# A change to a kernel

A Trainium2 kernel in raw Bass. Each change is traced through the code before it is run; then its result is given, and at the end why.

## The inputs

From the reference program:

~~~python
kernel_name = 'mk_macaron_d1_jaxref_r4_77d11f'
_drawn_inputs = setup_inputs
def setup_inputs(seed: int=0):
    np.random.seed(seed)
    _w = jnp.asarray
    def _L0_attn_setup():
        import jax, jax.numpy as jnp
        import numpy as np
        D_MODEL = 512
        N_HEAD = 16
        HEAD_DIM = D_MODEL // N_HEAD
        SCALE = 1.0 / HEAD_DIM ** 0.5
        key = jax.random.key(seed)
        kx, kq, kk, kv, ko = jax.random.split(key, 5)
        std = 1.0 / np.sqrt(D_MODEL)
        return {'x': jax.random.normal(kx, (2, 512, D_MODEL), dtype=jnp.float32), 'w_q': jax.random.normal(kq, (D_MODEL, D_MODEL), dtype=jnp.float32) * std, 'w_k': jax.random.normal(kk, (D_MODEL, D_MODEL), dtype=jnp.float32) * std, 'w_v': jax.random.normal(kv, (D_MODEL, D_MODEL), dtype=jnp.float32) * std, 'w_o': jax.random.normal(ko, (D_MODEL, D_MODEL), dtype=jnp.float32) * std}
    _L0_attn_in = _L0_attn_setup()
    def _L0_ffn_setup():
        import jax, jax.numpy as jnp
        import numpy as np
        @jax.custom_vjp
        def ste_sign(x):
            return jnp.sign(x)
        def _ste_fwd(x):
            return (jnp.sign(x), None)
        def _ste_bwd(_, g):
            return (g,)
        ste_sign.defvjp(_ste_fwd, _ste_bwd)
        D_MODEL = 512
        D_HIDDEN = 2048
        key = jax.random.key(seed)
        k_x, k_up, k_dn = jax.random.split(key, 3)
        x = jax.random.normal(k_x, (2, 512, D_MODEL), dtype=jnp.float32)
        up_weight = jax.random.normal(k_up, (D_HIDDEN, D_MODEL), dtype=jnp.float32) * 0.02
        down_weight = jax.random.normal(k_dn, (D_MODEL, D_HIDDEN), dtype=jnp.float32) * 0.02
        up_scale = jnp.ones((D_HIDDEN,), dtype=jnp.float32)
        down_scale = jnp.ones((D_MODEL,), dtype=jnp.float32)
        output_scale = jnp.ones((1,), dtype=jnp.float32)
        return {'x': x, 'up_weight': up_weight, 'down_weight': down_weight, 'up_scale': up_scale, 'down_scale': down_scale, 'output_scale': output_scale}
    _L0_ffn_in = _L0_ffn_setup()
    _d = {'L0_attn_x': _L0_attn_in['x'], 'L0_attn_w_q': _L0_attn_in['w_q'], 'L0_attn_w_k': _L0_attn_in['w_k'], 'L0_attn_w_v': _L0_attn_in['w_v'], 'L0_attn_w_o': _L0_attn_in['w_o'], 'L0_ffn_up_weight': _L0_ffn_in['up_weight'], 'L0_ffn_down_weight': _L0_ffn_in['down_weight'], 'L0_ffn_up_scale': _L0_ffn_in['up_scale'], 'L0_ffn_down_scale': _L0_ffn_in['down_scale'], 'L0_ffn_output_scale': _L0_ffn_in['output_scale']}
    _x0 = _d['L0_attn_x']
    _d['L0_attn_x'] = jax.random.normal(jax.random.fold_in(jax.random.key(seed), 1), (2, 2048, 512), dtype=_x0.dtype)
    del _x0
    return _d
def setup_inputs(seed=0):
    import zlib
    import numpy as np
    out = dict(_drawn_inputs(seed))
    spreads = {'L0_ffn_up_scale': (1.0, 0.2), 'L0_ffn_down_scale': (1.0, 0.2)}
    factors = {'L0_attn_w_q': 8.0, 'L0_attn_w_k': 8.0, 'L0_attn_w_v': 8.0, 'L0_attn_w_o': 8.0}
    for name, (base, spread) in spreads.items():
        noise = np.random.default_rng([zlib.crc32(name.encode()), seed]).standard_normal(out[name].shape)
        drawn = base * np.exp(spread * noise) if base else spread * noise
        out[name] = jnp.asarray(drawn.astype(out[name].dtype))
    for name, factor in factors.items():
        out[name] = (out[name] * factor).astype(out[name].dtype)
    return out
~~~

## The kernel

This version passes the check below. Parts that the changes do not touch are left out, as marked.

~~~python
import concourse.bass as bass
from concourse import mybir
from contextlib import ExitStack
F32 = mybir.dt.float32
F32R = mybir.dt.float32r
ALU = mybir.AluOpType
ACT = mybir.ActivationFunctionType
AX = mybir.AxisListType
P = 128
BATCH, SEQ, D, HID = 2, 2048, 512, 2048
TOK = BATCH * SEQ
HEADS, HD = 16, 32
SCALE = 1.0 / HD ** 0.5
EPS = 1e-5
CH = 512
NCH = TOK // CH
DT = D // P
HT = HID // P
KT = SEQ // P
QC = SEQ // CH
NH = BATCH * HEADS
# ... lines 22 to 26 left out
HALF = (slice(0, DT // 2), slice(DT // 2, DT))
class Norm:
    def __init__(self, nc, ctx, tag, ones_mean):
        def sb(n, shape, dt=F32):
            return ctx.enter_context(nc.sbuf_tensor(f"{tag}_{n}", shape, dt))
        self.nc, self.ones = nc, ones_mean
        self.pair = sb("pair", [P, 2, CH])
        self.sum = sb("sum", [P, CH])
        self.sum_hi, self.sum_lo = sb("sum_hi", [P, CH], F32R), sb("sum_lo", [P, CH], F32R)
        self.var, self.std = sb("var", [P, CH]), sb("std", [P, CH])
        self.inv, self.tmp = sb("inv", [P, CH]), sb("tmp", [P, CH])
        self.cent = sb("cent", [P, DT, CH])
        self.work = sb("work", [P, DT, CH])
        self.mean_ps = ctx.enter_context(nc.psum_tensor(f"{tag}_mean", [P, CH], F32))
        self.var_ps = ctx.enter_context(nc.psum_tensor(f"{tag}_varps", [P, CH], F32))
# ... lines 42 to 44 left out
    def vector(self, dve, k, m, x, lo, hi):
# ... lines 46 to 48 left out
        if k == 0:
            ins = nc.vector.tensor_tensor(self.pair[:], x[:, 0:2, :], x[:, 2:4, :], ALU.add)
        elif k == 1:
            ins = nc.vector.tensor_tensor(self.sum[:], self.pair[:, 0, :], self.pair[:, 1, :], ALU.add)
        elif k == 2:
            ins = nc.vector.tensor_copy(self.sum_hi[:], self.sum[:])
        elif k == 3:
            ins = nc.vector.tensor_tensor(self.sum_lo[:], self.sum[:], f32(self.sum_hi[:]), ALU.subtract)
        elif k == 4:
            dve.wait_ge(self.pe, m * 2 + 1)
            mean = self.mean_ps[:].unsqueeze(1).to_broadcast([P, DT, CH])
            ins = nc.vector.tensor_tensor(self.cent[:], x, mean, ALU.subtract)
        elif k == 5:
            dve.wait_ge(self.act, m * NA + 1)
            ins = nc.vector.tensor_tensor(self.pair[:], self.work[:, 0:2, :], self.work[:, 2:4, :], ALU.add)
        elif k == 6:
            ins = nc.vector.tensor_tensor(self.sum[:], self.pair[:, 0, :], self.pair[:, 1, :], ALU.add)
        elif k == 7:
            ins = nc.vector.tensor_copy(self.sum_hi[:], self.sum[:])
        elif k == 8:
            ins = nc.vector.tensor_tensor(self.sum_lo[:], self.sum[:], f32(self.sum_hi[:]), ALU.subtract)
        elif k == 9:
            dve.wait_ge(self.pe, m * 2 + 2)
            ins = nc.vector.tensor_scalar(self.var[:], self.var_ps[:], EPS, None, ALU.add)
        elif k == 10:
            dve.wait_ge(self.act, m * NA + 2)
            ins = nc.vector.reciprocal(self.inv[:], self.std[:])
        elif k == 11:
            ins = nc.vector.scalar_tensor_tensor(self.tmp[:], self.var[:], -0.5, self.inv[:], ALU.mult, ALU.mult)
        elif k == 12:
            ins = nc.vector.tensor_tensor(self.tmp[:], self.tmp[:], self.inv[:], ALU.mult)
        elif k == 13:
            ins = nc.vector.scalar_tensor_tensor(self.inv[:], self.tmp[:], 1.5, self.inv[:], ALU.add, ALU.mult)
        elif k in (14, 15):
            h = HALF[k - 14]
            inv = self.inv[:].unsqueeze(1).to_broadcast([P, DT // 2, CH])
            ins = nc.vector.tensor_tensor(self.work[:, h, :], self.cent[:, h, :], inv, ALU.mult)
        else:
            h = HALF[k - 16]
            dve.wait_ge(self.act, m * NA + k - 13)
            ins = nc.vector.tensor_tensor(lo[:, h, :], self.work[:, h, :], f32(hi[:, h, :]), ALU.subtract)
        ins.then_inc(self.dve, 1)
    def scalar(self, act, k, m, hi):
        nc = self.nc
        act.wait_ge(self.dve, m * NV + (5, 10, 15, 16)[k])
        if k == 0:
            ins = nc.scalar.activation(self.work[:], self.cent[:], ACT.Square)
        elif k == 1:
            ins = nc.scalar.activation(self.std[:], self.var[:], ACT.Sqrt)
        else:
            h = HALF[k - 2]
            ins = nc.scalar.activation(hi[:, h, :], self.work[:, h, :], ACT.Copy)
        ins.then_inc(self.act, 1)
# ... lines 102 to 107 left out
class Stream:
    def __init__(self, nc, ctx, tag, ones_mean):
        def sb(n, dt=F32):
            return ctx.enter_context(nc.sbuf_tensor(f"{tag}_{n}", [P, DT, CH], dt))
        self.x = [sb(f"x{i}") for i in range(2)]
        self.out = sb("out")
        self.hi = [sb(f"hi{i}", F32R) for i in range(2)]
        self.lo = [sb(f"lo{i}", F32R) for i in range(2)]
# ... lines 116 to 124 left out
class Signs:
    def __init__(self, nc, ctx, tag, up_raw, down_raw, stages):
        self.nc, self.up_raw, self.down_raw, self.stages = nc, up_raw, down_raw, stages
        self.up = ctx.enter_context(nc.sbuf_tensor(f"{tag}_up_w", [P, DT, HID], F32R))
        self.down = ctx.enter_context(nc.sbuf_tensor(f"{tag}_down_w", [P, HT, D], F32R))
# ... lines 130 to 140 left out
        dst = self.up[:, q, :] if q < 4 else self.down[:, 4 * (q - 4):4 * (q - 3), :].rearrange("p a b -> p (a b)")
        self.nc.scalar.activation(dst, self.stage(q), ACT.Sign).then_inc(self.made, 1)
class HeadOut:
    def __init__(self, nc, ctx, att, sums_scr, inv_all):
        def sb(n, shape):
            return ctx.enter_context(nc.sbuf_tensor(f"head_{n}", shape, F32))
        self.nc, self.att, self.sums_scr, self.inv_all = nc, att, sums_scr, inv_all
        self.raw, self.total = sb("raw", [P, CH]), sb("total", [P, CH])
        self.tot_t, self.inv_t = sb("tot_t", [P, KT]), sb("inv_t", [P, KT])
        self.out_copied = ctx.enter_context(nc.semaphore("head_out_copied"))
        self.sums_copied = ctx.enter_context(nc.semaphore("head_sums_copied"))
        self.out_stored = ctx.enter_context(nc.semaphore("head_out_stored"))
        self.sums_moved = ctx.enter_context(nc.semaphore("head_sums_moved"))
        self.inv_stored = ctx.enter_context(nc.semaphore("head_inv_stored"))
        self.divided = ctx.enter_context(nc.semaphore("head_divided"))
    def copy_out(self, act, H, o_ps):
        if not isinstance(H, int) or H > 0:
            act.wait_ge(self.out_stored, 16 * QC * H)
        self.nc.scalar.activation(self.raw[:], o_ps[:], ACT.Copy).then_inc(self.out_copied, 1)
# ... lines 160 to 166 stand in the diff
            eng.dma_start(self.att[bass.ds(row, HD), bass.ds(col + c * CH, CH)], self.raw[c * HD:(c + 1) * HD, :]).then_inc(self.out_stored, 16)
    def move_sums(self, eng, H, head, col):
        eng.wait_ge(self.sums_copied, H + 1)
        eng.dma_start(self.sums_scr[:, :], self.total[0:P:HD, :]).then_inc(self.sums_moved, 16)
        eng.wait_ge(self.sums_moved, 32 * H + 16)
        if not isinstance(H, int) or H > 0:
            eng.wait_ge(self.divided, H)
        eng.dma_start(self.tot_t[:], self.sums_scr.rearrange("a (b c) -> (a b) c", c=KT)).then_inc(self.sums_moved, 16)
        eng.wait_ge(self.divided, H + 1)
        eng.dma_start(self.inv_all[bass.ds(head, 1), bass.ds(col, SEQ)].rearrange("a (b c) -> (a b) c", c=KT),
                      self.inv_t[:]).then_inc(self.inv_stored, 16)
    def invert(self, dve, H):
        dve.wait_ge(self.sums_moved, 32 * H + 32)
        if not isinstance(H, int) or H > 0:
            dve.wait_ge(self.inv_stored, 16 * H)
        self.nc.vector.reciprocal(self.inv_t[:], self.tot_t[:]).then_inc(self.divided, 1)
OP_LOADS = 16 * (1 + P // HD)
class OProj:
    def __init__(self, nc, ctx, st, att, wo, inv_all):
        self.nc, self.st, self.att, self.wo, self.inv_all = nc, st, att, wo, inv_all
        self.inv_b = ctx.enter_context(nc.sbuf_tensor("op_inv_b", [P, DT, CH], F32))
# ... lines 188 to 193 left out
    def bank(self, t):
        return (self.st.norm.mean_ps, self.st.norm.var_ps)[t % 2]
    def load(self, sp, m):
        sp.dma_start(self.st.norm.cent[:], chunk(self.att, m)).then_inc(self.loaded, 16)
        if not isinstance(m, int) or m > 0:
            sp.wait_ge(self.scaled, m)
        per = P // HD
        for i in range(per):
            src = self.inv_all[i::per, bass.ds(m * CH, CH)]
            sp.dma_start(self.inv_b[i * HD:(i + 1) * HD, :, :],
                         src.unsqueeze(0).to_broadcast([HD, DT, CH])).then_inc(self.loaded, 16)
# ... lines 205 to 207 left out
    def split_hi(self, act, m, j):
        act.wait_ge(self.scaled, m + 1)
        self.nc.scalar.activation(self.st.hi[j][:], self.st.norm.cent[:], ACT.Copy).then_inc(self.hi_done, 1)
# ... lines 211 to 214 left out
    def product(self, pe, m, j, t):
# ... lines 216 to 220 left out
        for dt in range(DT):
            for p, q in PARTS3:
                ins = self.nc.tensor.matmul(self.bank(t)[:], self.wo[p][:, dt, t * P:(t + 1) * P], parts[q][:, dt, :],
                                            start=(dt == 0 and (p, q) == (0, 0)),
                                            stop=(dt == DT - 1 and (p, q) == (1, 0)))
        ins.then_inc(self.ready, 1)
    def add(self, dve, m, j, t):
        dve.wait_ge(self.ready, DT * m + t + 1)
        x = self.st.x[j][:, t, :]
        self.nc.vector.tensor_tensor(x, self.bank(t)[:], x, ALU.add).then_inc(self.added, 1)
def chunk(ap, n):
    return ap[:, :, bass.ds(n * CH, CH)]
def ffn_phase(nc, tag, st, signs, x_in, x_out, next_in, vecs, qkv_stage=None, oproj=None):
    with ExitStack() as ctx:
        def sb(n, shape, dt=F32):
            return ctx.enter_context(nc.sbuf_tensor(f"{tag}_{n}", shape, dt))
        def ps(n):
            return ctx.enter_context(nc.psum_tensor(f"{tag}_{n}", [P, CH], F32))
        def sem(n):
            return ctx.enter_context(nc.semaphore(f"{tag}_{n}"))
        RING, RAW = 4, 2
        hid_hi, hid_lo = sb("hid_hi", [P, RING, CH], F32R), sb("hid_lo", [P, RING, CH], F32R)
        hid = sb("hid", [P, RAW, CH])
        norm, x, parts = st.norm, st.x, (st.hi, st.lo)
        up_ps = [ps(f"up{i}") for i in range(2)]
        down_ps = [ps(f"down{i}") for i in range(DT)]
        up_ready = sem("up_ready")
        up_read = sem("up_read")
        hid_ready = sem("hid_ready")
        hid_used = sem("hid_used")
        down_read = sem("down_read")
# ... lines 252 to 265 left out
        with nc.Block() as block:
# ... lines 267 to 270 left out
            def ahead(last, j):
                return next_in is not None or not (last and j)
            @block.sync
            def _(sp):
                sp.sem_inc(out_stored, 16)
# ... lines 276 to 285 left out
                if qkv_stage:
                    for w, raw in enumerate(qkv_stage["raw"]):
                        sp.dma_start(qkv_stage["buf"][:, w], raw).then_inc(qkv_stage["loaded"], 16)
                def pair(cp, last):
                    for j in range(2):
                        n = 2 * cp + j
                        if oproj and not last:
# ... lines 293 to 295 left out
                        if not last:
                            st.load(sp, j, x_in, n + 2)
                        elif j == 0 and next_in is not None:
# ... lines 299 to 305 left out
            def _(dve):
                dve.sem_inc(hid_ready, RAW)
                dve.sem_inc(down_read, 1)
# ... lines 309 to 312 left out
                if oproj:
                    for t in range(DT):
                        oproj.add(dve, 0, 0, t)
# ... lines 316 to 321 left out
                def pair(cp, last):
                    for j in range(2):
                        n = 2 * cp + j
                        for ht in range(HT):
# ... lines 326 to 328 left out
                            if ahead(last, j):
                                if ht == ADD_AT:
                                    dve.wait_ge(st.loaded[1 - j], 16 * (cp + j) + 16)
                                if oproj and ADD_AT <= ht < ADD_AT + DT:
                                    oproj.add(dve, n + 1, 1 - j, ht - ADD_AT)
# ... lines 334 to 337 left out
                        if oproj and not last:
# ... lines 339 to 342 left out
                        for dt in range(DT):
                            ins = nc.vector.scalar_tensor_tensor(st.out[:, dt, :], down_ps[dt][:], vecs["down"][:, dt:dt + 1],
                                                                 x[j][:, dt, :], ALU.mult, ALU.add)
                        ins.then_inc(down_read, 1)
                pairs(dve, pair)
            @block.scalar
            def _(act):
                act.sem_inc(up_read, 2)
# ... lines 351 to 353 left out
                for k, upto in enumerate((2, 3, 5, 5) if oproj else (1, 3, 5, 5)):
# ... lines 355 to 380 left out
            def _(pe):
                pe.sem_inc(hid_used, RING)
# ... lines 383 to 388 left out
                def pair(cp, last):
                    for j in range(2):
                        n = 2 * cp + j
                        pe.wait_ge(norm.dve, NV * (n + 1))
                        for ht in range(HT + LAG):
                            if ht < HT:
                                pe.wait_ge(up_read, n * HT + ht + 1)
                                for dt in range(DT):
                                    for i, part in enumerate(parts):
                                        ins = nc.tensor.matmul(up_ps[ht % 2][:], signs.up[:, dt, ht * P:(ht + 1) * P],
                                                               part[j][:, dt, :], start=(dt == 0 and i == 0),
                                                               stop=(dt == DT - 1 and i == 1))
                                ins.then_inc(up_ready, 1)
                            if oproj and ADD_AT <= ht < ADD_AT + DT and ahead(last, j):
                                oproj.product(pe, n + 1, 1 - j, ht - ADD_AT)
                            if ht in PE_AT and not oproj and ahead(last, j):
                                norm.tensor(pe, PE_AT[ht], n + 1)
                            h = ht - LAG
                            if h >= 0:
# ... lines 408 to 412 left out
                                for dt in range(DT):
                                    for i, part in enumerate((hid_hi, hid_lo)):
                                        ins = nc.tensor.matmul(down_ps[dt][:], signs.down[:, h, dt * P:(dt + 1) * P],
                                                               part[:, h % RING, :], start=(h == 0 and i == 0),
                                                               stop=(h == HT - 1 and i == 1))
                                ins.then_inc(hid_used, 1)
                            if ht in PE_AT and oproj and ahead(last, j):
                                norm.tensor(pe, PE_AT[ht], n + 1)
                pairs(pe, pair)
def qkv_phase(nc, st, x_in, m0, l0, w_st, w_loaded, qk_parts, v_scr):
    with ExitStack() as ctx:
        def sb(n, shape, dt=F32):
            return ctx.enter_context(nc.sbuf_tensor(f"qkv_{n}", shape, dt))
        def sem(n):
            return ctx.enter_context(nc.semaphore(f"qkv_{n}"))
        w_hi, w_lo = sb("w_hi", [P, 3, DT, D], F32R), sb("w_lo", [P, 3, DT, D], F32R)
        norm, xh, xl = st.norm, st.hi, st.lo
        RING = 4
        o_hi, o_lo = sb("o_hi", [P, RING, CH], F32R), sb("o_lo", [P, RING, CH], F32R)
        o_v = sb("o_v", [P, RING, CH])
        out_ps = [ctx.enter_context(nc.psum_tensor(f"qkv_o{i}", [P, CH], F32)) for i in range(RING)]
        w_rounded, w_split = sem("w_rounded"), sem("w_split")
        out_ready = sem("out_ready")
        act_read = sem("act_read")
        out_read = sem("out_read")
        stored = [sem(f"stored{i}") for i in range(RING)]
        NT = 12
        PER = 80
        W_PARTS = [(slice(None), 0, slice(None), slice(i * P, (i + 1) * P)) for i in range(DT)] + [(slice(None), w) for w in (1, 2)]
        BEFORE = (16, 48, 80)
        with nc.Block() as block:
            @block.sync
            def _(sp):
                for s in range(RING):
                    sp.sem_inc(stored[s], 16)
# ... lines 448 to 450 left out
                def pair(cp, last):
                    for j in range(2):
                        n = 2 * cp + j
                        if not last:
                            sp.wait_ge(norm.dve, NV * (n + 1 + m0))
                            st.load(sp, j, x_in, n + 2)
                        for t in range(NT):
                            sp.wait_ge(out_read, RING + n * NT + t + 1)
                            s = t % RING
                            if t < 8:
                                rows = slice((t % 4) * P, (t % 4 + 1) * P)
                                for part, src in ((0, o_hi), (1, o_lo)):
                                    dst = qk_parts[t // 4][part][rows, bass.ds(n * CH, CH)]
                                    sp.dma_start(dst, f32(src[:, s, :])).then_inc(stored[s], 16)
                            else:
                                sp.dma_start(v_scr[bass.ds(n * CH + (t - 8) * P, P), :], o_v[:, s, :]).then_inc(stored[s], 16)
# ... lines 467 to 475 left out
            def _(dve):
                dve.sem_inc(out_read, RING)
                for i, part in enumerate(W_PARTS):
                    dve.wait_ge(w_rounded, i + 1)
                    nc.vector.tensor_tensor(w_lo[part], w_st[part], f32(w_hi[part]), ALU.subtract).then_inc(w_split, 1)
                def pair(cp, last):
                    for j in range(2):
                        n = 2 * cp + j
                        if not (last and j):
# ... lines 485 to 487 left out
                        for t in range(NT):
# ... lines 489 to 497 left out
                            if not (last and j):
# ... lines 499 to 504 left out
            def _(act):
                act.wait_ge(w_loaded, 48)
                for part in W_PARTS:
                    nc.scalar.activation(w_hi[part], w_st[part], ACT.Copy).then_inc(w_rounded, 1)
                def pair(cp, last):
                    for j in range(2):
                        n = 2 * cp + j
                        for t in range(NT):
                            s = t % RING
                            if t < 8:
                                act.wait_ge(stored[s], n * PER + BEFORE[t // 4])
                                act.wait_ge(out_ready, n * NT + t + 1)
                                nc.scalar.activation(o_hi[:, s, :], out_ps[s][:], ACT.Copy).then_inc(act_read, 1)
                            if not (last and j):
# ... lines 519 to 524 left out
            def _(pe):
                w = (w_hi, w_lo)
                def pair(cp, last):
                    for j in range(2):
# ... lines 529 to 531 left out
                        for t in range(NT):
# ... lines 533 to 536 left out
                            for dt in range(DT):
                                for a, b in PARTS3:
# ... lines 539 to 542 left out
                                    ins = nc.tensor.matmul(out_ps[t % RING][:], left, right,
                                                           start=(dt == 0 and (a, b) == (0, 0)),
                                                           stop=(dt == DT - 1 and (a, b) == (1, 0)))
                            ins.then_inc(out_ready, 1)
                            if t in PE_AT and not (last and j):
                                norm.tensor(pe, PE_AT[t], n + 1 + m0)
                with pe.Fori(0, NCH // 2 - 1) as cp:
                    pair(cp, False)
                pair(NCH // 2 - 1, True)
def bank_order(units, banks, second):
    ages, bank = list(range(banks)), []
    for i in range(units):
        b = ages.pop(1 if i in second else 0)
        ages.append(b)
        bank.append(b)
    assert ages == list(range(banks))
    last = {b: u - units for u, b in enumerate(bank)}
    freed = []
    for i, b in enumerate(bank):
        freed.append(last[b] + 1)
        last[b] = i
    return bank, freed
def attention_phase(nc, qk_parts, v_scr, head_out, ident, ones_sum, wo_raw, wo):
    NB = 4
    KQ, KM = 3 * HD, 3 * HD + 2
# ... lines 568 to 583 stand in the diff
        def ps(n):
            return ctx.enter_context(nc.psum_tensor(f"att_{n}", [P, CH], F32))
        def sem(n):
            return ctx.enter_context(nc.semaphore(f"att_{n}"))
        q_st = [sb(f"q{i}", [P, SEQ], F32R) for i in range(NB)]
        k_st = [sb(f"k{i}", [P, SEQ], F32R) for i in range(NB)]
# ... lines 590 to 601 stand in the diff
        neg_dve, neg_pe = sem("neg_dve"), sem("neg_pe")
# ... lines 603 to 612 stand in the diff
        with nc.Block() as block:
            def groups(eng, body):
                body(0, True, False)
                with eng.Fori(1, NH // NB - 1) as g:
                    body(g, False, False)
                body(NH // NB - 1, False, True)
            @block.sync
            def _(sp):
                def load(b, row, col):
                    for which, st in ((0, q_st[b]), (1, k_st[b])):
                        for i, part in enumerate(((0, 0, 1), (0, 1, 0))[which]):
                            sp.dma_start(f32(st[i * HD:(i + 1) * HD, :]),
                                         qk_parts[which][part][bass.ds(row, HD), bass.ds(col, SEQ)]).then_inc(loaded[b], 16)
                    sp.dma_start(v_st[b][:], v_scr[bass.ds(col, SEQ), bass.ds(row, HD)].rearrange("(t p) d -> p t d", p=P)
                                 ).then_inc(loaded[b], 16)
                def max_rows(b, H):
                    for r, rows in enumerate((neg_hi, neg_lo)):
                        sp.wait_ge(neg_dve, NEG * H + 2 + r)
                        sp.dma_start(f32(q_st[b][KQ + r:KQ + r + 1, :].rearrange("o (t p) -> o t p", p=P)),
                                     f32(rows[:])).then_inc(neg_loaded, 16)
                for b in range(3):
                    load(b, b * HD, 0)
                sp.dma_start(prob[PR - 1][:], wo_raw.rearrange("p a b -> p (a b)")).then_inc(wo_loaded, 16)
                max_rows(0, 0)
                def body(g, first, last):
                    for j in range(NB):
                        H = NB * g + j
                        if not (last and j):
                            sp.wait_ge(s_ready, UNITS * H)
                            sp.wait_ge(p_used, PR + KT * H)
                            X = H + 3
                            load((j + 3) % NB, X % HEADS * HD, X // HEADS * SEQ)
                        if not (first and j == 0):
                            Y = H - 1
                            head_out.store_out(sp, Y, Y % HEADS * HD, Y // HEADS * SEQ)
                            head_out.move_sums(sp, Y, Y % HEADS, Y // HEADS * SEQ)
                        if not (last and j == NB - 1):
                            max_rows((j + 1) % NB, H + 1)
                groups(sp, body)
                head_out.store_out(sp, NH - 1, (HEADS - 1) * HD, SEQ)
                head_out.move_sums(sp, NH - 1, HEADS - 1, SEQ)
                sp.wait_ge(head_out.out_stored, 16 * QC * NH)
                sp.wait_ge(head_out.inv_stored, 16 * NH)
            @block.gpsimd
            def _(pool):
                for b in range(NB):
                    nc.gpsimd.memset(f32(k_st[b][KQ:KM, :]), 1.0).then_inc(ones_set, 1)
                pool.sem_inc(summed, NA_)
                pool.wait_ge(ones_set, NB)
# ... lines 662 to 691 stand in the diff
                    if again:
                        dve.wait_ge(neg_loaded, 32 * h)
# ... lines 694 to 707 stand in the diff
                        for kt in range(KT):
# ... lines 709 to 719 stand in the diff
                                head_out.invert(dve, H - 1)
                groups(dve, body)
                head_out.invert(dve, NH - 1)
            @block.scalar
            def _(act):
                act.sem_inc(exp_done, SR)
                act.wait_ge(wo_loaded, 16)
                nc.scalar.activation(wo[0][:].rearrange("p a b -> p (a b)"), prob[PR - 1][:], ACT.Copy).then_inc(wo_done, 1)
                act.wait_ge(wo_done, 2)
                def body(g, first, last):
                    for j in range(NB):
                        H = NB * g + j
# ... lines 732 to 740 stand in the diff
                                                     scale=SCALE).then_inc(exp_done, 1)
                                if c == 1 and not (first and j == 0):
                                    if kt == G:
                                        act.wait_ge(p_used, PR + KT * H)
# ... lines 745 to 756 stand in the diff
                pe.wait_ge(ones_set, NB)
                def scores(H, j, kt, c):
                    i = kt * QC + c
# ... lines 760 to 770 stand in the diff
                def out_tile(H, b, kt):
                    pe.wait_ge(exp_done, SR + UNITS * H + QC * (kt + 1))
                    if kt == 0 and not (isinstance(H, int) and H == 0):
                        pe.wait_ge(head_out.out_copied, H)
                    for c in range(QC):
# ... lines 776 to 807 stand in the diff
                        pe.wait_ge(neg_loaded, 32 * (H + 1))
                        for u in range(NG):
# ... lines 810 to 826 stand in the diff
                                    out_tile(H, j, kt)
# ... lines 828 to 838 stand in the diff
        def sb(n, shape, dt=F32):
            return ctx.enter_context(nc.sbuf_tensor(n, shape, dt))
        def dram(n, shape, dt=F32):
            return nc.dram_tensor(n, shape, dt, kind="Internal").ap()
        x1 = dram("x_after_ffn", [P, DT, TOK])
        qk_parts = [[dram(f"{n}_{part}", [D, TOK]) for part in ("hi", "lo")] for n in ("q", "k")]
        v_scr = dram("v_rows", [TOK, D])
        att = dram("attention_out", [D, TOK])
        sums_scr, inv_all = dram("prob_sums", [QC, CH]), dram("prob_inverse", [HEADS, TOK])
        ones_mean = sb("ones_mean", [P, P], F32R)
        ones_sum = sb("ones_sum", [P, HD])
        ident = sb("ident", [P, P])
        up_s, down_s, out_s = sb("up_s", [P, HT]), sb("down_s", [P, DT]), sb("out_s", [P, 1])
        vecs = {"up": up_s, "down": down_s}
        const_loaded = ctx.enter_context(nc.semaphore("const_loaded"))
        const_set = ctx.enter_context(nc.semaphore("const_set"))
        scale_set = ctx.enter_context(nc.semaphore("scale_set"))
        with ExitStack() as span:
            st = Stream(nc, span, "s1", ones_mean)
            with nc.Block() as block:
# ... lines 859 to 865 left out
                def _(pool):
                    nc.gpsimd.memset(f32(ones_mean[:]), 1.0 / D)
                    nc.gpsimd.memset(ones_sum[:], 1.0)
# ... lines 869 to 885 left out
        with ExitStack() as span:
            wo = [span.enter_context(nc.sbuf_tensor(f"wo_{part}", [P, DT, D], F32R)) for part in ("hi", "lo")]
            head_out = HeadOut(nc, span, att, sums_scr, inv_all)
            attention_phase(nc, qk_parts, v_scr, head_out, ident, ones_sum, w_oT, wo)
# ... lines 890 to 893 left out
def kernel(L0_attn_x, L0_attn_w_q, L0_attn_w_k, L0_attn_w_v, L0_attn_w_o, L0_ffn_up_weight, L0_ffn_down_weight,
# ... lines 895 to 902 left out
    arrays = {
        "xT": tiles(x.reshape(TOK, D).T),
        "w_qT": tiles(np.asarray(L0_attn_w_q).T),
        "w_kT": tiles(np.asarray(L0_attn_w_k).T),
        "w_vT": tiles(np.asarray(L0_attn_w_v).T),
        "w_oT": tiles(np.asarray(L0_attn_w_o).T),
        "upT": tiles(np.asarray(L0_ffn_up_weight).T),
        "downT": tiles(np.asarray(L0_ffn_down_weight).T),
        "up_scale": np.ascontiguousarray(np.asarray(L0_ffn_up_scale).reshape(HT, P).T),
        "down_scale": np.ascontiguousarray(np.asarray(L0_ffn_down_scale).reshape(DT, P).T),
# ... lines 913 to 920 left out
    return np.ascontiguousarray(got.transpose(1, 0, 2).reshape(D, TOK).T).reshape(BATCH, SEQ, D)
~~~

## The check

Each version is built for the chip and then run in the instruction-level simulator with its race detector on. The run must end, and the outputs must be finite and agree with the reference within bounds. A version can fail by a data race, a semaphore race, a deadlock, NaN or inf, wrong values, a read of memory that it has not written, or a refusal by the build. The simulator fills memory that was never written with NaN and refuses most reads of bytes that still belong to an earlier tile.

## Change 1, to the kernel above

~~~diff
--- before.py
+++ after.py
@@ -160,7 +160,7 @@
     def copy_sums(self, act, H, t_ps):
         if not isinstance(H, int) or H > 0:
             act.wait_ge(self.sums_moved, 32 * H)
-        self.nc.scalar.activation(self.total[:], t_ps[:], ACT.Copy).then_inc(self.sums_copied, 1)
+        self.nc.scalar.activation(self.total[:], t_ps, ACT.Copy).then_inc(self.sums_copied, 1)
     def store_out(self, eng, H, row, col):
         eng.wait_ge(self.out_copied, H + 1)
         for c in range(QC):
@@ -568,16 +568,19 @@
     LEAD, G = 4, 2
     NG = KT // G
     PR = 8
-    SR, MR = 3, 3
+    SR = 3
     UNITS = KT * QC
     S_BANK, S_FREED = bank_order(UNITS, SR, (23, 46))
-    M_BANK, M_FREED = bank_order(UNITS, MR, (22, 51))
-    POOLED = (0, 1, 2, 3, 4, 6, 7, 9, 10, 12, 13)
-    DIRECT = tuple(kt for kt in range(KT) if kt not in POOLED)
-    NA_ = len(POOLED) - 1
+    PAIRS, AHEAD = KT * 2, LEAD * 2
+    SUMS_AT, TURN_AT = 4 * G, 14 * G
+    POOLED = (0, 1, 3, 5, 6, 8, 10, 11, 13, 15)
+    MOVED = tuple(kt for kt in range(KT) if kt not in POOLED)
+    NA_, ND_ = len(POOLED) - 1, len(MOVED)
     PER = 7 * 16
     TURN = KT - LEAD + 1
     NEG = 3
+    def bank(p):
+        return (p + (p >= SUMS_AT) + (p >= TURN_AT)) % 2
     with ExitStack() as ctx:
         def sb(n, shape, dt=F32):
             return ctx.enter_context(nc.sbuf_tensor(f"att_{n}", shape, dt))
@@ -590,12 +593,13 @@
         v_st = [sb(f"v{i}", [P, KT, HD]) for i in range(NB)]
         prob = [sb(f"p{i}", [P, SEQ]) for i in range(PR)]
         acc = [sb(f"acc{i}", [P, SEQ]) for i in range(2)]
-        row_max = [sb(f"row_max{i}", [P, KT, QC]) for i in range(2)]
+        dma_acc = [sb(f"dma_acc{i}", [P, SEQ]) for i in range(2)]
+        row_max = [sb(f"row_max{i}", [P, KT, 2]) for i in range(2)]
         neg_max = sb("neg_max", [P, KT])
         neg_hi, neg_lo = sb("neg_hi", [KT, P], F32R), sb("neg_lo", [KT, P], F32R)
         s_ps = [ps(f"s{i}") for i in range(SR)]
-        m_ps = [ps(f"m{i}") for i in range(MR)]
-        o_ps, t_ps = ps("o"), ps("t")
+        m_ps = [ctx.enter_context(nc.psum_tensor(f"att_m{i}", [P, 2 * CH], F32)) for i in range(2)]
+        o_ps = ps("o")
         loaded = [sem(f"loaded{i}") for i in range(NB)]
         ones_set = sem("ones_set")
         m_ready, m_read = sem("m_ready"), sem("m_read")
@@ -603,10 +607,11 @@
         neg_loaded = sem("neg_loaded")
         s_ready, exp_done = sem("s_ready"), sem("exp_done")
         p_used = sem("p_used")
-        summed = sem("summed")
+        summed, dma_summed = sem("summed"), sem("dma_summed")
+        move_begun = sem("move_begun")
         t_ready = sem("t_ready")
-        FIRST_AFTER = (TURN + 1 + LEAD) % KT * QC
-        t_bank = m_ps[M_BANK[FIRST_AFTER]]
+        sums_ps = m_ps[SUMS_AT % 2]
+        t_bank = m_ps[(TURN_AT + 1) % 2]
         wo_loaded, wo_done = sem("wo_loaded"), sem("wo_done")
         def adds_before(kt):
             return max(1, POOLED.index(kt))
@@ -662,30 +667,47 @@
                 pool.wait_ge(wo_done, 1)
                 nc.gpsimd.tensor_tensor(wo[1][:].rearrange("p a b -> p (a b)"), prob[PR - 1][:],
                                         f32(wo[0][:].rearrange("p a b -> p (a b)")), ALU.subtract).then_inc(wo_done, 1)
+                def add(H, j, first, kt):
+                    i = POOLED.index(kt)
+                    pool.wait_ge(exp_done, SR + UNITS * H + QC * (kt + 1))
+                    if i == 1:
+                        if not (first and j < 2):
+                            pool.wait_ge(t_ready, H - 1)
+                        a = prob[POOLED[0] % PR]
+                    else:
+                        pool.wait_ge(summed, NA_ * (H + 1) + i - 1)
+                        a = acc[j % 2]
+                    nc.gpsimd.tensor_tensor(acc[j % 2][:], a[:], prob[kt % PR][:], ALU.add).then_inc(summed, 1)
+                def move(H, j, first, kt):
+                    i = MOVED.index(kt)
+                    pool.wait_ge(exp_done, SR + UNITS * H + QC * (kt + 1))
+                    if i == 0:
+                        if not (first and j < 2):
+                            pool.wait_ge(t_ready, H - 1)
+                        if not (first and j == 0):
+                            pool.wait_ge(dma_summed, 16 * ND_ * H)
+                        pool.sem_inc(move_begun, 1)
+                        nc.gpsimd.dma_start(dma_acc[j % 2][:], prob[kt % PR][:]).then_inc(dma_summed, 16)
+                    else:
+                        pool.wait_ge(dma_summed, 16 * (ND_ * H + i))
+                        pool.sem_inc(move_begun, 1)
+                        nc.gpsimd.dma_start(dma_acc[j % 2][:], prob[kt % PR][:], accum_op=ALU.add).then_inc(dma_summed, 16)
                 def body(g, first, last):
                     for j in range(NB):
                         H = NB * g + j
-                        for i, kt in enumerate(POOLED):
-                            if i == 0:
-                                continue
-                            pool.wait_ge(exp_done, SR + UNITS * H + QC * (kt + 1))
-                            if i == 1:
-                                if not (first and j < 2):
-                                    pool.wait_ge(t_ready, H - 1)
-                                a = prob[POOLED[0] % PR]
+                        for kt in range(1, KT):
+                            if kt in POOLED:
+                                add(H, j, first, kt)
                             else:
-                                pool.wait_ge(summed, NA_ * (H + 1) + i - 1)
-                                a = acc[j % 2]
-                            nc.gpsimd.tensor_tensor(acc[j % 2][:], a[:], prob[kt % PR][:], ALU.add).then_inc(summed, 1)
+                                move(H, j, first, kt)
                 groups(pool, body)
             @block.vector
             def _(dve):
-                dve.sem_inc(m_read, MR)
-                def reduce_unit(T, odd, qt, c):
-                    dve.wait_ge(m_ready, QC * T + c + 1)
-                    nc.vector.tensor_reduce(row_max[odd][:, qt, c:c + 1], m_ps[M_BANK[qt * QC + c]][:], axis=AX.X, op=ALU.max).then_inc(m_read, 1)
-                def negate(T_end, odd):
-                    dve.wait_ge(m_read, MR + QC * T_end)
+                def reduce_pair(N, m, odd, qt, half):
+                    dve.wait_ge(m_ready, N + 1)
+                    nc.vector.tensor_reduce(row_max[odd][:, qt, half:half + 1], m_ps[m][:], axis=AX.X, op=ALU.max).then_inc(m_read, 1)
+                def negate(N_end, odd):
+                    dve.wait_ge(m_read, N_end)
                     nc.vector.tensor_reduce(neg_max[:], row_max[odd][:], axis=AX.X, op=ALU.max, negate=True).then_inc(neg_dve, 1)
                 def rows_out(h, again):
                     dve.wait_ge(neg_pe, h + 1)
@@ -694,14 +716,12 @@
                     nc.vector.tensor_copy(neg_hi[:], t_bank[0:KT, 0:P]).then_inc(neg_dve, 1)
                     dve.wait_ge(neg_dve, NEG * h + 2)
                     nc.vector.tensor_tensor(neg_lo[:], t_bank[0:KT, 0:P], f32(neg_hi[:]), ALU.subtract).then_inc(neg_dve, 1)
-                for qt in range(KT):
-                    for c in range(QC):
-                        reduce_unit(qt, 0, qt, c)
-                negate(KT, 0)
+                for n in range(PAIRS):
+                    reduce_pair(n, n % 2, 0, n // 2, n % 2)
+                negate(PAIRS, 0)
                 rows_out(0, False)
-                for qt in range(LEAD):
-                    for c in range(QC):
-                        reduce_unit(KT + qt, 1, qt, c)
+                for n in range(AHEAD):
+                    reduce_pair(PAIRS + n, n % 2, 1, n // 2, n % 2)
                 def body(g, first, last):
                     for j in range(NB):
                         H = NB * g + j
@@ -709,11 +729,12 @@
                             step_max = not (last and (j == NB - 1 or (j == NB - 2 and kt + LEAD >= KT)))
                             qt = (kt + LEAD) % KT
                             odd = (j + 1 + (kt + LEAD) // KT) % 2
-                            for c in range(QC):
+                            for half in range(2):
+                                p = 2 * kt + half
                                 if step_max:
-                                    reduce_unit(KT * (H + 1) + kt + LEAD, odd, qt, c)
-                                if kt == TURN - 1 and c == 0 and not (last and j == NB - 1):
-                                    negate(KT * (H + 2), (j + 1) % 2)
+                                    reduce_pair(PAIRS * (H + 1) + AHEAD + p, bank(p), odd, qt, half)
+                                if kt == TURN - 1 and half == 0 and not (last and j == NB - 1):
+                                    negate(PAIRS * (H + 2), (j + 1) % 2)
                             if kt == TURN and not (last and j == NB - 1):
                                 rows_out(H + 1, True)
                             if not (first and j == 0) and kt == 8:
@@ -732,9 +753,11 @@
                         for kt in range(KT):
                             act.wait_ge(p_used, KT * H + kt + 1)
                             old = (kt - PR) % KT
+                            h_old = H if kt >= PR else H - 1
                             if old in POOLED:
-                                h_old = H if kt >= PR else H - 1
                                 act.wait_ge(summed, NA_ * (h_old + 1) + adds_before(old))
+                            elif not (first and j == 0 and kt < PR):
+                                act.wait_ge(dma_summed, 16 * (ND_ * h_old + MOVED.index(old) + 1))
                             for c in range(QC):
                                 act.wait_ge(s_ready, UNITS * H + QC * kt + c + 1)
                                 nc.scalar.activation(prob[kt % PR][:, c * CH:(c + 1) * CH], s_ps[S_BANK[kt * QC + c]][:], ACT.Exp,
@@ -745,12 +768,12 @@
                                         head_out.copy_out(act, H - 1, o_ps)
                                     if kt == 2 * G:
                                         act.wait_ge(t_ready, H)
-                                        head_out.copy_sums(act, H - 1, t_ps)
+                                        head_out.copy_sums(act, H - 1, sums_ps[:, 0:CH])
                 groups(act, body)
                 act.wait_ge(p_used, PR + KT * NH)
                 head_out.copy_out(act, NH - 1, o_ps)
                 act.wait_ge(t_ready, NH)
-                head_out.copy_sums(act, NH - 1, t_ps)
+                head_out.copy_sums(act, NH - 1, sums_ps[:, 0:CH])
             @block.tensor
             def _(pe):
                 pe.sem_inc(p_used, PR)
@@ -760,11 +783,11 @@
                     pe.wait_ge(exp_done, SR + UNITS * H + S_FREED[i])
                     nc.tensor.matmul(s_ps[S_BANK[i]][:], k_st[j][0:KM, kt * P:(kt + 1) * P],
                                      q_st[j][0:KM, c * CH:(c + 1) * CH], start=True, stop=True).then_inc(s_ready, 1)
-                def maxima(b, T, qt, c):
-                    i = qt * QC + c
-                    pe.wait_ge(m_read, MR + QC * (T - qt) + M_FREED[i])
-                    nc.tensor.matmul(m_ps[M_BANK[i]][:], q_st[b][0:KQ, qt * P:(qt + 1) * P], k_st[b][0:KQ, c * CH:(c + 1) * CH],
-                                     start=True, stop=True).then_inc(m_ready, 1)
+                def maxima(m, b, qt, c):
+                    ins = nc.tensor.matmul(m_ps[m][:, c % 2 * CH:(c % 2 + 1) * CH], q_st[b][0:KQ, qt * P:(qt + 1) * P],
+                                           k_st[b][0:KQ, c * CH:(c + 1) * CH], start=True, stop=True)
+                    if c % 2:
+                        ins.then_inc(m_ready, 1)
                 def transpose_max(h):
                     pe.wait_ge(neg_dve, NEG * h + 1)
                     nc.tensor.transpose(t_bank[0:KT, 0:P], neg_max[:], ident[:]).then_inc(neg_pe, 1)
@@ -776,32 +799,39 @@
                         rows = slice(c * HD, (c + 1) * HD)
                         ins = nc.tensor.matmul(o_ps[rows, :], v_st[b][:, kt, :], prob[kt % PR][:, c * CH:(c + 1) * CH],
                                                start=(kt == 0), stop=(kt == KT - 1))
-                    if kt in DIRECT:
-                        if kt == DIRECT[0] and not (isinstance(H, int) and H == 0):
-                            pe.wait_ge(head_out.sums_copied, H)
-                        for c in range(QC):
-                            rows = slice(c * HD, (c + 1) * HD)
-                            ins = nc.tensor.matmul(t_ps[rows, :], ones_sum[:], prob[kt % PR][:, c * CH:(c + 1) * CH],
-                                                   start=(kt == DIRECT[0]), stop=False)
                     ins.then_inc(p_used, 1)
-                def pooled_sums(H, b2):
+                def sums(H, b2):
                     pe.wait_ge(summed, NA_ * (H + 2))
                     for c in range(QC):
                         rows = slice(c * HD, (c + 1) * HD)
-                        ins = nc.tensor.matmul(t_ps[rows, :], ones_sum[:], acc[b2][:, c * CH:(c + 1) * CH],
-                                               start=False, stop=True)
+                        nc.tensor.matmul(sums_ps[rows, 0:CH], ones_sum[:], acc[b2][:, c * CH:(c + 1) * CH], start=True, stop=False)
+                    pe.wait_ge(dma_summed, 16 * ND_ * (H + 1))
+                    for c in range(QC):
+                        rows = slice(c * HD, (c + 1) * HD)
+                        ins = nc.tensor.matmul(sums_ps[rows, 0:CH], ones_sum[:], dma_acc[b2][:, c * CH:(c + 1) * CH], start=False, stop=True)
                     ins.then_inc(t_ready, 1)
+                def half_free(N, H, p, first):
+                    if p == SUMS_AT + 1 and not first:
+                        pe.wait_ge(head_out.sums_copied, H)
+                    elif p == TURN_AT + 1:
+                        pe.wait_ge(neg_dve, NEG * (H + 2))
+                    elif p in (SUMS_AT, TURN_AT) or (p == SUMS_AT + 1 and first):
+                        pe.wait_ge(m_read, N)
+                    else:
+                        pe.wait_ge(m_read, N - 1)
                 pe.wait_ge(loaded[0], PER)
-                for qt in range(KT):
-                    for c in range(QC):
-                        maxima(0, qt, qt, c)
-                pe.wait_ge(m_read, MR + UNITS)
+                for n in range(PAIRS):
+                    if n >= 2:
+                        pe.wait_ge(m_read, n - 1)
+                    for c in (n % 2 * 2, n % 2 * 2 + 1):
+                        maxima(n % 2, 0, n // 2, c)
                 transpose_max(0)
                 pe.wait_ge(loaded[1], PER)
                 pe.wait_ge(neg_dve, NEG)
-                for qt in range(LEAD):
-                    for c in range(QC):
-                        maxima(1, KT + qt, qt, c)
+                for n in range(AHEAD):
+                    pe.wait_ge(m_read, PAIRS + max(n - 1, 0))
+                    for c in (n % 2 * 2, n % 2 * 2 + 1):
+                        maxima(n % 2, 1, n // 2, c)
                 def body(g, first, last):
                     for j in range(NB):
                         H = NB * g + j
@@ -810,17 +840,17 @@
                             for kt in range(G * u, G * u + G):
                                 step_max = not (last and (j == NB - 1 or (j == NB - 2 and kt + LEAD >= KT)))
                                 b, qt = ((j + 1) % NB, kt + LEAD) if kt + LEAD < KT else ((j + 2) % NB, kt + LEAD - KT)
-                                T = KT * (H + 1) + kt + LEAD
                                 if step_max and kt == KT - LEAD:
                                     pe.wait_ge(loaded[b], PER * (g + 1 + (j + 2) // NB))
                                 for c in range(QC):
                                     scores(H, j, kt, c)
                                     if step_max:
-                                        if kt == TURN + 1 and c == 0:
-                                            pe.wait_ge(neg_dve, NEG * (H + 2))
-                                        maxima(b, T, qt, c)
+                                        p = 2 * kt + c // 2
+                                        if c % 2 == 0:
+                                            half_free(PAIRS * (H + 1) + AHEAD + p, H, p, first and j == 0)
+                                        maxima(bank(p), b, qt, c)
                             if G * u <= TURN < G * u + G and not (last and j == NB - 1):
-                                pe.wait_ge(m_read, MR + UNITS * (H + 2) + (M_FREED[FIRST_AFTER] if step_max else 0))
+                                pe.wait_ge(m_read, PAIRS * (H + 1) + AHEAD + TURN_AT - 1 if step_max else PAIRS * (H + 2))
                                 transpose_max(H + 1)
                             for kt in range(G * u - G, G * u):
                                 if kt >= 0:
@@ -828,11 +858,13 @@
                                 elif not (first and j == 0):
                                     out_tile(H - 1, (j - 1) % NB, KT + kt)
                             if u == 1 and not (first and j == 0):
-                                pooled_sums(H - 1, (j - 1) % 2)
+                                if step_max:
+                                    pe.wait_ge(m_read, PAIRS * (H + 1) + AHEAD + SUMS_AT - 1)
+                                sums(H - 1, (j - 1) % 2)
                 groups(pe, body)
                 for kt in range(KT - G, KT):
                     out_tile(NH - 1, NB - 1, kt)
-                pooled_sums(NH - 1, (NH - 1) % 2)
+                sums(NH - 1, (NH - 1) % 2)
 def macaron_kernel(nc, xT, w_qT, w_kT, w_vT, w_oT, upT, downT, up_scale, down_scale, output_scale, outT):
     ctx = ExitStack()
     with ctx:
~~~

### Trace

1. Hunks, in order.
   - `copy_sums` takes a PSUM slice instead of a tensor.
   - Constants: `MR`, `M_BANK` and `DIRECT` go. `PAIRS`=32, `AHEAD`=8, `SUMS_AT`=8, `TURN_AT`=28, ten `POOLED` tiles and six `MOVED` tiles (2,4,7,9,12,14) come, with `NA_`=9, `ND_`=6 and `bank(p)`.
   - Buffers: two `dma_acc`, `row_max` with 2 columns, two `m_ps` of 1024 fp32, no `t_ps`. New semaphores are `dma_summed` and `move_begun`; `sums_ps`=`m_ps[0]` and `t_bank`=`m_ps[29%2]`=`m_ps[1]`.
   - Pool: `add` and `move`. DVE: `reduce_pair`, `negate`. ACT: new wait on `dma_summed`.
   - PE: `maxima`, `sums`, `half_free`, new prologue waits, a changed wait before the transpose, and final sums.

2. Space. PSUM holds 3 score banks + 2×2 + 1 = 8 banks, which fits exactly. SBUF in this phase is q and k 64 KiB, v 8, prob 64, acc 16, `dma_acc` 16, `wo` 16, head buffers about 4, and small ones. That is about 190 KiB against roughly 208 usable, so there is room.

3. Operand legality. A maxima matmul writes `c % 2 * CH` to the next 512 columns, which is one bank. `reduce_pair` reads 1024 columns across two banks on DVE; the Trainium skill's advanced details page says one instruction may read several PSUM banks. The accumulating DMA is issued from gpsimd, fp32 to fp32 and SBUF to SBUF, with 128 partitions and 2048 elements. The DMA page ties accumulate to that queue. All are legal.

4. Prologue maxima. PE n=0,1 go free; n=2 waits `m_read` ≥ 1, so pair 0 is read; n=31 waits 30, so pair 29 is read. Is the removed wait before `transpose_max(0)` missed? The transpose waits `neg_dve` ≥ 1, and `negate(PAIRS,0)` itself waits `m_read` ≥ 32, so `m_ps[1]` is read out. After `neg_dve` ≥ 3, the ahead pairs wait 32, 32, 33, ..., 38. n=2 waits 33, so pair 32 is read. Correct, and the initial `sem_inc(m_read, MR)` is consistently gone from the counts.

5. Banks in a head. p=0..7 use 0,1,...,1. p=8 uses 1, p=9 uses 0, and so on to p=27 at 0. p=28 uses 0, 29 uses 1, 30 uses 0, 31 uses 1. With B=32(H+1)+8, pair p has index B+p.
   - p=0 waits B-1: the previous head's p=30 (bank 0) is read.
   - p=8 waits B+8: p=7 (bank 1) is read.
   - p=10 waits B+9: p=8 is read.
   - p=11 waits B+10: p=9 is read.
   - p=28 waits B+28: p=27 is read.
   - p=30 waits B+29: p=28 is read.

   DVE uses the same `bank(p)`, qt and half, and PE has `p = 2 * kt + c // 2`. They match.

6. Sums window. `sums(H-1)` follows kt=2,3 (p=4..7) and first waits `m_read` ≥ B+7, so p=6, the last user of `m_ps[0]`, is read. p=9 is the next writer and waits `sums_copied` ≥ H, exactly the copy of head H-1. For H=0 no sums exist and it waits B+9, which p=8's read meets. Does it hang? ACT copies at kt=4, c=1. PE has already issued scores kt=4 c=0,1,2 before stalling at p=9, so ACT reaches the copy. It waits `t_ready` ≥ H, already issued, and `sums_moved` ≥ 32(H-1), which head H-1's move and DVE's invert at kt=8 supply. No cycle.

7. Transpose window. TURN=13 falls in u=6, after p=24..27. PE waits B+27, so p=26, the last user of `m_ps[1]`, is read. Negation comes at kt=12 after p=24, while its head's last pair is p=23: B+24 = 32(H+2), the argument given. DVE consumes p=27, already issued, then does `rows_out`. p=28 goes to the other tensor, and p=29 waits `neg_dve` ≥ 3(H+2), after both reads of `t_bank`. In the last group at j=2, kt=12 onward has no maxima; the wait becomes 32(H+2), whose last pair is p=23. It can be met.

8. Accumulation flags in `sums`. Four start=True matmuls write 32 partitions each in one bank, then four start=False add `dma_acc`. Does a later start clear an earlier quadrant's bits? The PSUM page puts the zero region at bank × written quadrant, so the four groups are independent. Nothing else writes that bank between the two halves.

9. Pool adds. `acc` at i=1 takes `prob[0]` + `prob[1]` after `exp_done` for kt=1, and later adds wait `summed` ≥ 9(H+1)+i-1. Overwriting `acc[j%2]` waits `t_ready` ≥ H-1, the sums of H-2; H=0,1 need none. ACT's release of old=15 is 9(H_old+1)+9, and for H=0 at kt=7 this is 9, met by the initial increment.

10. Moves. H=0: kt=2 is a plain copy, giving 16. kt=4 waits 16 and gives 32; kt=14 waits 80 and gives 96. H=1's first waits 96; a middle head H=2 waits 192 and `t_ready` ≥ 1. So only one DMA is ever in flight on this semaphore, and the partial-increment hazard of shared DMA semaphores does not arise. The two accumulates on the same bytes are separated by a full completion. The copy initialises `dma_acc` before any accumulate reads it. `move_begun` has increments from Pool only and no waiter.

11. Source slots. The DMA reads `prob[kt%8]` after `exp_done`. ACT at kt=10, H=0 has old=2 and waits 16; at kt=6, H=1, old=14 waits 96. For H=0 and kt<8 there is no previous tile. All six moved tiles are covered by `MOVED.index(old) + 1`. Pool handles kt in order, and its needs for head H are exps of that tile, earlier adds and moves, and `t_ready` ≥ H-1, given in head H-1. ACT's wait concerns tiles eight back, so no cycle forms.

12. Removed wait. `sums_copied` used to be waited on in `out_tile` for every head. In the last head no maxima run, so p=9's wait is absent. `sums(30)` at H=31 follows copy 29, waited on in H=30 (`sums_copied` ≥ 30). For `sums(31)` nothing waits directly for copy 30. PE has waited, in `out_tile(31,15)`, for all exps of head 31. Copy 30 sits at kt=4 on ACT, ahead of the later ones of them in a strict FIFO queue. Does the later increment cover the earlier copy? Other tails count completions that way, such as `st.out`'s four DVE instructions with one increment on the last, but that is DVE and not proof for ACT. The Trainium skill names ACT as strict FIFO; dozens of later exps have completed, so a real overlap is excluded, and a detector with in-order completion accepts it.

13. `sums(H)` waits `summed` ≥ 9(H+2) and `dma_summed` ≥ 96(H+1). For H=31 these are 297 and 3072, both reached exactly. Numerically the six moved tiles plus ten pooled tiles give all 16 tiles once, in fp32.

14. Weighing. No bank, count or flag is found wrong. The riskiest access is the final overwrite of `sums_ps` while the copy of head 30 could be pending, closed by `pe.wait_ge(exp_done, SR + UNITS * H + QC * (kt + 1))` together with ACT's order. Next is the accumulating DMA, closed by `pool.wait_ge(dma_summed, 16 * (ND_ * H + i))`. The forecast is a pass, with a data race at the last sums as the residual risk.

Verdict before the run: it passes the check (chance of passing: 84 in 100).

### Result

The version passed the check. It also gave the right result on a Trainium2 chip.

## Why change 1 passed

A near version failed with a semaphore race:

~~~text
SemaphoreRace: PE (I-10266) waits for semaphore $147 att_dma_summed >= 96, which can be met by Pool (I-4812) (incremented it to 96) and also by Pool (I-4820) (incremented it to 112): on hardware the wait may pass after either.
~~~

From that version to this one:

~~~diff
--- before.py
+++ after.py
@@ -685,4 +685,6 @@
                         if not (first and j < 2):
                             pool.wait_ge(t_ready, H - 1)
+                        if not (first and j == 0):
+                            pool.wait_ge(dma_summed, 16 * ND_ * H)
                         pool.sem_inc(move_begun, 1)
                         nc.gpsimd.dma_start(dma_acc[j % 2][:], prob[kt % PR][:]).then_inc(dma_summed, 16)
~~~

The easiest place to break is the step from one head to the next on `dma_summed`, which counts DMAs of every head. `sums` waits `16 * ND_ * (H + 1)`, which is 96 for H=0. Within a head each accumulate first waits for the DMA before it. The first copy of the next head goes to the other `dma_acc`, so no data dependence orders it after the last accumulate. The line that orders it is `pool.wait_ge(dma_summed, 16 * ND_ * H)`: for H=1 Pool waits 96 before it issues the copy that brings the count to 112.

The near version lacks exactly that wait, and the message names PE's wait for 96 as open to Pool's increments to 96 and to 112. ACT does not close the gap: its wait for tile 14 of head 0 stands at `kt` 6 of head 1, while the copy needs only the exps of `kt` 2.

The message gives the rule in this case: an increment that a wait did not count must be ordered after that wait or after the increments that it counted. The Trainium skill's DMA page gives the mechanism: up to 16 engines finish independently, so two DMAs in flight on one semaphore can fill a count before the earlier one has landed. Stale `dma_acc` data on a chip in the near version is possible, but not run.

The trace in hindsight. The forecast was right. Step 10 decided it: it counted "H=1's first waits 96" and concluded that one DMA is in flight at a time, which is the property that the near version lacks. Step 14 credited only the wait with `+ i` for the DMA chain and ranked the `sums_ps` overwrite higher, although step 10 had covered the cross-head wait.

Step 12 is false in "waited on in `out_tile` for every head": the removed wait exempted H=0 and covered heads 1 to 31. Its doubt about the copy of head 30 before the sums of head 31 is settled for the checker by the pass. The right chip result is consistent with ACT's strict FIFO queue. Step 6 is wrong if "head H-1's move" means the move of that head's sums, which itself waits for this copy. The count 32(H-1) is completed by the move of head H-2's sums, which Sync issues in the body of head H-1, and DVE's invert at `kt` 8 of that body only follows it. The conclusion that no cycle forms stands. No deciding step rested on left-out lines.

To carry over. When a chain of DMAs on one running semaphore continues into a second buffer, check that the first DMA of the new round is ordered after the full count of the old round, or after the waits on the old round's counts, even where the two buffers do not overlap.
